# A change to a kernel

A Trainium2 kernel in raw Bass. Each change is traced through the code before it is run; then its result is given, and at the end why.

## The inputs

From the reference program:

~~~python
kernel_name = 'mk_decoder_preln_d1_seqx_r8_f0fbf6'
~~~

The reference program's inputs, by name, type and shape:

~~~text
x: float32 [4, 512, 128]
ctx_1024: float32 [4, 77, 128]
L0_attn_W_query: float32 [128, 128]
L0_attn_W_key: float32 [128, 128]
L0_attn_W_value: float32 [128, 128]
L0_xattn_fm_w: float32 [8, 8]
L0_xattn_fm_b: float32 [8]
L0_xattn_fc_w: float32 [128, 256]
L0_xattn_fc_b: float32 [128]
L0_ffn_Wqkv: float32 [6, 128, 3072]
L0_ffn_q_scale: float32 [6, 64]
L0_ffn_k_scale: float32 [6, 64]
L0_ffn_Wo: float32 [6, 1024, 128]
L0_ffn_ln_g: float32 [6, 128]
L0_ffn_ln_b: float32 [6, 128]
L0_ffn_W1: float32 [6, 128, 682]
L0_ffn_b1: float32 [6, 682]
L0_ffn_W2: float32 [6, 341, 128]
L0_ffn_b2: float32 [6, 128]
~~~

## The kernel

This version passes the check below. Parts that the changes do not touch are left out, as marked.

~~~python
from contextlib import ExitStack
import numpy as np
import concourse.bass as bass
from concourse import mybir
ALU = mybir.AluOpType
ACT = mybir.ActivationFunctionType
AX = mybir.AxisListType
F32 = mybir.dt.float32
BF16 = mybir.dt.bfloat16
I32 = mybir.dt.int32
P = 128
D = 128
BATCH, SEQ = 4, 512
GPB = SEQ // P
DEPTH = 6
NIT = DEPTH * BATCH
HEADS, DH = 16, 64
INNER = HEADS * DH
WIN = 32
PAIRS = HEADS // 2
FF = 341
FCH = [(0, 128), (128, 128), (256, FF - 256)]
CTX = 77
XH, XE, XF = 16, 8, 16
ATT_SCALE = 1.0 / float(np.sqrt(128.0))
# ... lines 26 to 32 stand in the diff
    f = np.float32
    half = np.arange(0, DH, 2, dtype=f)
    inv_freq = (f(1.0) / np.power(f(10000.0), half / f(DH))).astype(f)
    t = np.arange(SEQ, dtype=f)
    ang = (t[:, None] * inv_freq[None, :]).astype(f).astype(np.float64)
    base = ((half + f(0.4 * DH)) / f(1.4 * DH)).astype(f)
    power = ((t - SEQ // 2) / f(WIN // 2)).astype(f)
# ... lines 40 to 69 left out
def need(eng, semaphore, value):
    if isinstance(value, int) and value <= 0:
        return
    eng.wait_ge(semaphore, value)
# ... lines 74 to 81 left out
def bcast(ap, axis, n):
    u = ap.unsqueeze(axis)
    shape = list(u.shape)
    shape[axis] = n
    return u.broadcast_to(shape)
# ... lines 87 to 90 left out
        def sb(name, shape, dt=F32):
            return ctx.enter_context(nc.sbuf_tensor(name, shape, dt))
# ... lines 93 to 122 left out
def front(nc, part, a, k):
    bank, stream, skip, ident, identb, maskb, rot = (
        k[n] for n in ("bank", "stream", "skip", "ident", "identb", "maskb", "rot"))
    def sb(name, shape, dt=F32):
        return part.enter_context(nc.sbuf_tensor("front_" + name, shape, dt))
    def sem(name):
        return part.enter_context(nc.semaphore("front_" + name))
# ... lines 130 to 177 left out
    s_x, s_w, s_zero, s_bd, s_id = sem("x_in"), sem("weights_in"), sem("bd_zeroed"), sem("bd_in"), sem("ident_made")
    s_const, s_nb, s_prep, s_prepped = sem("const_ready"), sem("fmbn_ready"), sem("prep_made"), sem("prep_out")
    s_xn, s_xnT_p, s_xnT = sem("xn_ready"), sem("xnT_made"), sem("xnT_ready")
    s_qp_p, s_qp, s_va_p, s_va = sem("qp_made"), sem("qp_ready"), sem("va_made"), sem("va_ready")
    s_sc, s_nm, s_pa, s_paT_p, s_paT = sem("scores_made"), sem("max_ready"), sem("p_ready"), sem("pT_made"), sem("pT_ready")
    s_pv, s_att = sem("pv_made"), sem("att_added")
    s_cxs, s_cxT_p, s_cxT, s_zk, s_ek, s_zr, s_vx, s_kx = (
        sem(n) for n in ("cxs_ready", "cxT_made", "cxT_ready", "zk_made", "ek_ready", "zrow_ready", "vx_ready", "kx_ready"))
    s_zq, s_eq = sem("zq_made"), sem("eq_ready")
    s_xs, s_xd, s_xp, s_xm, s_xpT_p, s_xpT = (
        sem(n) for n in ("xscores_made", "xdiff_ready", "xp_ready", "xsum_ready", "xpT_made", "xpT_ready"))
    s_xav, s_xon, s_xoT_p, s_xoT, s_fc, s_xadd = (
        sem(n) for n in ("xav_made", "xon_ready", "xoT_made", "xoT_ready", "fc_made", "xatt_added"))
    s_link = sem("dve_link")
# ... lines 192 to 203 left out
    with nc.Block() as block:
        @block.sync
        def _(sp):
            for b in range(BATCH):
                sp.dma_start(stream[:, GPB * b:GPB * (b + 1), :], x_d[:, GPB * b:GPB * (b + 1), :]).then_inc(s_x, 16)
            for dst, src in consts[:7]:
                sp.dma_start(dst, src).then_inc(s_w, 16)
            sp.wait_ge(s_zero, 1)
            with nc.allow_non_contiguous_dma(reason="8 x 8 transposed blocks"):
                for h in range(XH):
                    r = slice(XE * h, XE * h + XE)
                    sp.dma_start(bd[r, r], a["L0_xattn_fm_w"].rearrange("e d -> d e")).then_inc(s_bd, 16)
        @block.gpsimd
        def _(pool):
# ... lines 218 to 226 left out
            for layer in range(DEPTH):
                for n, scl in enumerate((qscl, kscl)):
                    pool.tensor_tensor(
                        rot[:, layer, 2 * n:2 * n + 2, :].rearrange("p k (j d) -> p (k j) d", d=DH),
                        table[:, 2 * n:2 * n + 2, :].rearrange("p k (j d) -> p (k j) d", d=DH),
                        bcast(scl[:, layer, :], 1, 2 * GPB), ALU.mult).then_inc(s_const, 1)
# ... lines 233 to 336 left out
        def _(act):
            for dst, src in consts[7:]:
                act.dma_start(dst, src).then_inc(s_w, 16)
# ... lines 340 to 344 left out
            act.copy(fcT[:, :, :].rearrange("p c o -> p (c o)"), bank[0][:, 2 * P:4 * P]).then_inc(s_prepped, 1)
            act.wait_ge(s_nb, 1)
            with act.Fori(0, BATCH) as b:
                act.wait_ge(s_xnT_p, cnt(b, 2, 1))
                act.copy(xnT[:, :], bank[0][:, :]).then_inc(s_xnT, 1)
                act.wait_ge(s_qp_p, cnt(b, 1, 1))
                act.copy(qp[:, :], bank[1][:, :]).then_inc(s_qp, 1)
                act.wait_ge(s_va_p, cnt(b, 1, 1))
                act.copy(va[:, :, :].rearrange("p j d -> p (j d)"), bank[2][:, :]).then_inc(s_va, 1)
                act.copy(cxs[:, :], cx[:, b, :]).then_inc(s_cxs, 1)
                for i in range(GPB):
# ... lines 356 to 365 left out
                    act.copy(paT[:, i % 2, 0:w], tb[:, 0:w]).then_inc(s_paT, 1)
                act.wait_ge(s_cxT_p, cnt(b, 1, 1))
                act.copy(cxT[:, :], bank[2][:, 0:CTX]).then_inc(s_cxT, 1)
# ... lines 369 to 377 left out
                act.copy(xnT[:, :], bank[0][:, :]).then_inc(s_xnT, 1)
# ... lines 379 to 382 left out
                for n in range(N + 3):
# ... lines 384 to 389 left out
                    if 1 <= n < N + 1:
# ... lines 391 to 394 left out
                        act.copy(xpT[:, m % 2, :], bank[5 + m % 2][0:CTX, :]).then_inc(s_xpT, 1)
                    if n >= 3 and (n - 3) % NJ == NJ - 1:
                        g = (n - 3) // NJ
                        act.wait_ge(s_xoT_p, cnt(b, GPB, g + 1))
                        act.copy(xoT[:, :, :].rearrange("p c o -> p (c o)"), bank[1][:, 0:2 * P]).then_inc(s_xoT, 1)
        @block.vector
        def _(dve):
            links = [0]
            def link(ins, wait=True):
                links[0] += 1
                ins.then_inc(s_link, 1)
                if wait:
                    dve.wait_ge(s_link, links[0])
            dve.wait_ge(s_x, 16 * BATCH)
            dve.wait_ge(s_w, 16 * len(consts))
            with dve.Fori(0, BATCH) as b:
# ... lines 411 to 423 left out
                for i in range(GPB):
# ... lines 425 to 427 left out
                    dve.scalar_tensor_tensor(out=tile(i), in0=bank[2 * (i % 2)][:, 0:P], scalar=ainv[:, i:i + 1],
                                             in1=tile(i), op0=ALU.mult, op1=ALU.add).then_inc(s_att, 1)
# ... lines 430 to 437 left out
                dve.tensor_tensor(zrow[:, :], bank[2][0:CTX, 2 * P:3 * P], fmrow[:, :], ALU.add).then_inc(s_zr, 1)
                N = GPB * NJ
                for n in range(N + 4):
                    if n < N:
# ... lines 442 to 446 left out
                        dve.tensor_tensor(xd[:, n % 2, :].rearrange("p (h s) -> p h s", h=4), sc,
                                          bcast(xmax[:, n % 2, :], 2, CTX), ALU.subtract).then_inc(s_xd, 1)
                    if 1 <= n < N + 1:
# ... lines 450 to 452 left out
                        dve.tensor_reduce(xsum[:, g % 2, 4 * c:4 * c + 4],
                                          xp[:, m % 2, :].rearrange("p (h s) -> p h s", h=4),
                                          AX.X, ALU.add).then_inc(s_xm, 1)
                    if n >= 2 and (n - 2) % NJ == NJ - 1 and n - 2 < N:
# ... lines 457 to 462 left out
                        dve.tensor_tensor(xon[:, :, :], bank[7][:, 0:XH * XF].rearrange("p (h f) -> p h f", h=XH),
                                          bcast(xinv[:, :], 2, XF), ALU.mult).then_inc(s_xon, 1)
                    if n >= 4 and (n - 4) % NJ == NJ - 1:
                        g = (n - 4) // NJ
                        dve.wait_ge(s_fc, cnt(b, GPB, g + 1))
                        link(dve.tensor_tensor(tile(g), bank[2][:, 0:D], tile(g), ALU.add))
                        dve.tensor_tensor(tile(g), tile(g), fcb[:, :], ALU.add).then_inc(s_xadd, 1)
                dve.wait_ge(s_xadd, cnt(b, GPB, GPB))
                link(dve.tensor_copy(skip[:, bass.ds(b * GPB, GPB), :], stream[:, bass.ds(b * GPB, GPB), :]))
# ... lines 472 to 474 left out
def stack(nc, part, a, k, out):
    bank, stream, skip, ident, identb, maskb, rot = (
        k[n] for n in ("bank", "stream", "skip", "ident", "identb", "maskb", "rot"))
    def sb(name, shape, dt=F32):
# ... lines 479 to 485 stand in the diff
    w1 = sb("w1", [P, 2 * FF])
    w2 = sb("w2", [P, 3, D])
# ... lines 488 to 494 stand in the diff
    ssq = sb("ssq", [P, 2, 2 * HEADS])
    nrm = sb("nrm", [P, 2, 2 * HEADS])
    ntmp = sb("ntmp", [P, 2 * HEADS])
    qT = sb("qT", [P, PAIRS, P])
    kT = sb("kT", [P, PAIRS, WIN + SEQ])
    v_own = sb("v_own", [P, GPB, INNER])
    v_back = sb("v_back", [P, GPB, INNER])
# ... lines 502 to 509 left out
    f_x = sb("f_x", [P, GPB, D])
    f_xT = sb("f_xT", [P, SEQ + 1])
    f_n = sb("f_n", [P, GPB, D])
    f_nT = sb("f_nT", [P, SEQ])
    f_g = sb("f_g", [P, SEQ])
    f_h = sb("f_h", [P, 3, SEQ])
    st = sb("st", [P, GPB, 6])
    mv = sb("mv", [P, GPB, 2])
    lw = sb("lw", [P, 3, GPB])
    names = dict(
        zeroed="edges_zeroed", wq_in="wq_in", wk_in="wk_in", wv_in="wv_in", wo_in="wo_in", wf_in="ffn_weights_in",
        xs_r="xs_ready", xt_p="xT_made", xt_r="xT_ready", proj="proj_made", ab="cos_sin_ready", sqr="squares_ready",
# ... lines 522 to 531 stand in the diff
            self.it, self.j = it, j
        def on(self, off):
            return not isinstance(self.it, int) or 0 <= GPB * self.it + self.j + off < GPB * NIT
        def count(self, per, off, c):
            return self.it * (per * GPB) + (per * (self.j + off) + c)
        def idx(self, off):
            return (self.j + off) % GPB
        def slot(self, off):
            return (self.it * GPB + (self.j + off)) % (BATCH * GPB)
        def par(self, off):
            return (self.j + off) % 2
    def round_on(it, back):
# ... lines 544 to 550 stand in the diff
            body(it)
        with eng.Fori(2, LAST_LOOP) as it:
            body(it)
        for it in (NIT, NIT + 1):
            body(it)
    with nc.Block() as block:
        @block.sync
        def _(sp):
            def load(layer, part_no):
                w = w_d["Wqkv"][layer, :, :]
                cols = slice(INNER * part_no, INNER * (part_no + 1))
                sp.dma_start(wqkv[:, cols], w[:, cols]).then_inc(s[("wq_in", "wk_in", "wv_in")[part_no]], 16)
            def load_wo(layer):
                sp.dma_start(wo[:, :, :], w_d["Wo"][layer, :, :].rearrange("(c p) d -> p c d", p=P)).then_inc(s["wo_in"], 16)
            def load_ffn(layer):
                sp.dma_start(w1[:, :], w_d["W1"][layer, :, :]).then_inc(s["wf_in"], 16)
                w2_d = w_d["W2"][layer, :, :]
                sp.dma_start(w2[:, 0:2, :], w2_d[0:2 * P, :].rearrange("(c p) d -> p c d", p=P)).then_inc(s["wf_in"], 16)
                lo, m = FCH[2]
                sp.dma_start(w2[0:m, 2, :], w2_d[lo:lo + m, :]).then_inc(s["wf_in"], 16)
                col = lambda v, n: v.rearrange("(p o) -> p o", o=1)
                sp.dma_start(lng[:, :], col(w_d["ln_g"][layer, :], 1)).then_inc(s["wf_in"], 16)
                sp.dma_start(lnb[:, :], col(w_d["ln_b"][layer, :], 1)).then_inc(s["wf_in"], 16)
                b1 = w_d["b1"][layer, :]
                for n in range(2):
# ... lines 576 to 596 stand in the diff
        @block.tensor
        def _(pe):
            front_job = [None]
            def shared_bank(reader, value):
# ... lines 601 to 603 left out
            def transpose_x(q):
                if not q.on(1):
                    return
                shared_bank("xt_r", q.count(1, 1, 1))
                pe.wait_ge(s["xs_r"], q.count(1, 1, 1))
                pe.transpose(bank[7][:, 0:P], xs[:, q.par(1), :], ident[:, :]).then_inc(s["xt_p"], 1)
            def ffn_job(q, n):
                if not round_on(q.it, 2):
                    return
                row = q.it - 2
# ... lines 614 to 622 left out
                if n == 0:
                    pe.wait_ge(s["fx"], row + 1)
                    for c in range(GPB):
                        last = pe.transpose(b7[:, P * c:P * c + P], f_x[:, c, :], ident[:, :])
                elif n == 1:
                    pe.wait_ge(s["f1"], row + 1)
                    for c in range(GPB):
                        last = pe.transpose(b7[:, P * c:P * c + P], f_xT[:, P * c:P * c + P], ident[:, :])
                elif n == 2:
                    pe.wait_ge(s["wf_in"], weights_due(q.it, 2, DMAS_FFN))
                    pe.wait_ge(s["f3"], row + 1)
                    for c in range(GPB):
                        last = pe.transpose(b7[:, P * c:P * c + P], f_n[:, c, :], ident[:, :])
                elif n < 9:
                    c, value = (n - 3) // 2, (n - 3) % 2
                    lo, m = FCH[c]
                    if n == 3:
                        pe.wait_ge(s["f4"], row + 1)
                    col = lo if value else FF + lo
                    last = pe.matmul(b7[0:m, :], w1[:, col:col + m], f_nT[:, :], start=True, stop=True)
                else:
# ... lines 644 to 655 stand in the diff
                        need(pe, s["pT_r"], q.count(2, -4, half + 1))
                    else:
                        pe.wait_ge(s["qkT_r"], q.count(4, -2, half + 1))
                    for c in range(4):
                        pair = 4 * half + c
                        last = pe.transpose(bank[2 + half][:, P * c:P * c + P],
                                            qk_c[:, q.par(-2), kind, P * pair:P * pair + P], ident[:, :])
                    last.then_inc(s["qkT_p"], 1)
            def scores(q, half):
                b = bank[4 + half]
                if half == 0:
                    need(pe, s["av_r"], q.count(2, -4, 2))
                else:
                    need(pe, s["sub"], q.count(2, -3, 2))
# ... lines 670 to 687 left out
            def transpose_prob(q, half):
                pe.wait_ge(s["pn"], q.count(2, -3, half + 1))
                if q.on(-4):
                    pe.wait_ge(s["aT_r"], q.count(2, -4, half + 1))
                else:
                    need(pe, s["qkT_r"], q.count(4, -2, 3 + half))
# ... lines 694 to 697 left out
            def attend(q, half):
                if half == 0:
                    b = bank[6]
                    need(pe, s["av_r"], q.count(2, -4, 1))
                else:
                    b = bank[4]
                    if q.on(-2):
                        pe.wait_ge(s["sub"], q.count(2, -2, 1))
# ... lines 706 to 712 stand in the diff
                    pair = 4 * half + c
                    for w in range(4):
                        for hp in range(2):
                            half_w, wpar = w // 2, w % 2
                            r = slice(64 * half_w, 64 * half_w + 64)
                            v = (v_own if wpar else v_back)[r, j, DH * (2 * pair + hp):DH * (2 * pair + hp + 1)]
                            last = pe.matmul(b[WIN * w:WIN * w + WIN, DH * (2 * c + hp):DH * (2 * c + hp + 1)],
# ... lines 720 to 722 left out
            def transpose_att(q, half):
                pe.wait_ge(s["av_r"], q.count(2, -4, half + 1))
                if q.on(-2):
                    pe.wait_ge(s["qkT_r"], q.count(4, -2, 3 + half))
                else:
                    need(pe, s["pT_r"], q.count(2, -4, half + 1))
# ... lines 729 to 732 left out
            def out_proj(q):
                shared_bank("added", q.count(1, -4, 1))
                pe.wait_ge(s["aT_r"], q.count(2, -4, 2))
                if q.j == 0:
                    pe.wait_ge(s["wo_in"], weights_due(q.it, 1, 1))
                for c in range(PAIRS):
# ... lines 739 to 756 stand in the diff
            def body(it):
                first = Step(it, 0)
                if isinstance(it, int) and it > NIT:
                    front_job[0] = (s["added"], first.count(1, -5, 1))
                else:
                    front_job[0] = (s["xt_r"], first.count(1, 0, 1))
# ... lines 763 to 799 stand in the diff
        def _(act):
            def copy_x(q):
                if not q.on(2):
                    return
                need(act, s["xt_p"], q.count(1, 0, 1))
                act.copy(xs[:, q.par(2), :], stream[:, q.slot(2), :]).then_inc(s["xs_r"], 1)
            def shift_x(q):
# ... lines 807 to 814 stand in the diff
                kind, half = n // 2, n % 2
                act.wait_ge(s["qkT_p"], q.count(4, -2, n + 1))
                need(act, s["sc"], q.count(2, -3, 2))
                src = bank[2 + half][:, :].rearrange("p (c t) -> p c t", c=4)
                if kind == 0:
                    dst = qT[:, 4 * half:4 * half + 4, :]
                else:
                    lo = WIN + P * q.idx(-2)
                    dst = kT[:, 4 * half:4 * half + 4, lo:lo + P]
                act.copy(dst, src).then_inc(s["qkT_r"], 1)
            def store_attT(q, half):
                act.wait_ge(s["aT_p"], q.count(2, -4, half + 1))
                need(act, s["wo_p"], q.count(1, -5, 1))
                act.copy(attT[:, 4 * half:4 * half + 4, :].rearrange("p c t -> p (c t)"),
                         bank[2 + half][:, :]).then_inc(s["aT_r"], 1)
            def store_probT(q, half):
                act.wait_ge(s["pT_p"], q.count(2, -3, half + 1))
                need(act, s["av"], q.count(2, -4, 2))
                act.copy(pT[:, 4 * half:4 * half + 4, :].rearrange("p c t -> p (c t)"),
                         bank[2 + half][:, :]).then_inc(s["pT_r"], 1)
            def exponentials(q, half):
                act.wait_ge(s["sub"], q.count(2, -2, half + 1))
                need(act, s["pT_p"], q.count(2, -4, half + 1))
                act.activation(prob[:, q.par(-2), 512 * half:512 * half + 512], sdif[:, half, :],
                               ACT.Exp).then_inc(s["ex"], 1)
            def store_att(q, half):
                act.wait_ge(s["av"], q.count(2, -3, half + 1))
# ... lines 842 to 855 stand in the diff
                row = q.it - 2
                if n in (0, 1, 2, 3, 5, 7):
                    act.wait_ge(s["f_p"], row * FJOBS + (n + 1))
                if n == 0:
                    act.copy(f_xT[0:64, 0:SEQ], bank[7][0:64, :])
                    act.copy(f_xT[64:P, 1:SEQ + 1], bank[7][64:P, :]).then_inc(s["f1"], 1)
                elif n == 1:
                    act.copy(f_x[:, :, :].rearrange("p j d -> p (j d)"), bank[7][:, :]).then_inc(s["f2"], 1)
                elif n == 2:
                    act.activation(f_nT[:, :], bank[7][:, :], ACT.Identity, bias=lnb[:, 0:1],
                                   scale=lng[:, 0:1]).then_inc(s["f4"], 1)
                elif n in (3, 5, 7):
                    c = (n - 3) // 2
                    m = FCH[c][1]
                    if c > 0:
# ... lines 871 to 876 stand in the diff
                act.wait_ge(s["added"], (it - 1) * GPB)
                act.copy(f_x[:, :, :], stream[:, bass.ds(((it - 2) % BATCH) * GPB, GPB), :]).then_inc(s["fx"], 1)
            def body(it):
                copy_row(it)
# ... lines 881 to 917 stand in the diff
            rounds(act, body)
        @block.gpsimd
        def _(pool):
            def normalise(q, kind):
                pool.wait_ge(s["nr"], q.count(1, -1, 1))
                pool.wait_ge(s["rotd"], q.count(2, -1, kind + 1))
                x = qk_c[:, q.par(-1), kind, :].rearrange("p (h d) -> p h d", d=DH)
                pool.tensor_tensor(x, x, bcast(nrm[:, q.par(-1), HEADS * kind:HEADS * (kind + 1)], 2, DH),
                                   ALU.mult).then_inc(s["qkn"], 1)
            def normalise_prob(q, half):
                pool.wait_ge(s["ps"], q.count(2, -2, half + 1))
                x = prob[:, q.par(-2), 512 * half:512 * half + 512].rearrange("p (c s) -> p c s", s=64)
                pool.tensor_tensor(x, x, bcast(pinv[:, half, :], 2, 64), ALU.mult).then_inc(s["pn"], 1)
            def rotate(q, kind):
                pool.wait_ge(s["ab"], q.count(4, 0, 2 * kind + 2))
                x = qk_c[:, q.par(0), kind, :]
                pool.tensor_tensor(x, x, qk_s[:, q.par(0), kind, :], ALU.add).then_inc(s["rotd"], 1)
            def body(it):
                for j in range(GPB):
                    q = Step(it, j)
# ... lines 938 to 952 stand in the diff
            links = [0]
            def link(ins):
                links[0] += 1
                ins.then_inc(s["link"], 1)
                return links[0]
            def linked(n):
                dve.wait_ge(s["link"], n)
            norm_link = [0]
            def norm_step(q, n):
                if not q.on(-1):
                    return
                w, y = ssq[:, q.par(-1), :], nrm[:, q.par(-1), :]
                if n == 0:
                    dve.wait_ge(s["red"], q.count(4, -1, 4))
                    norm_link[0] = link(dve.tensor_scalar(w, w, 1e-24, None, ALU.max))
                    return
                linked(norm_link[0])
                if n == 1:
                    need(dve, s["qkn"], q.count(2, -3, 2))
                    norm_link[0] = link(rsqrt_guess(dve, y, w))
                    return
                ins = rsqrt_step(dve, (n - 2) % 3, y, w, ntmp[:, :])
                if n == 10:
                    ins.then_inc(s["nr"], 1)
                else:
                    norm_link[0] = link(ins)
            def score_max(q, half):
                dve.wait_ge(s["sc"], q.count(2, -2, half + 1))
                b = bank[4 + half][:, :].rearrange("p (c s) -> p c s", s=64)
                return link(dve.tensor_reduce(smax[:, half, :], b, AX.X, ALU.max))
            def score_sub(q, half, after):
                linked(after)
                need(dve, s["ex"], q.count(2, -3, half + 1))
                b = bank[4 + half][:, :].rearrange("p (c s) -> p c s", s=64)
                dve.tensor_tensor(sdif[:, half, :].rearrange("p (c s) -> p c s", s=64), b,
                                  bcast(smax[:, half, :], 2, 64), ALU.subtract).then_inc(s["sub"], 1)
            def prob_sum(q, half):
                dve.wait_ge(s["ex"], q.count(2, -2, half + 1))
                x = prob[:, q.par(-2), 512 * half:512 * half + 512].rearrange("p (c s) -> p c s", s=64)
                return link(dve.tensor_reduce(psm[:, half, :], x, AX.X, ALU.add))
            def prob_inv(q, half, after):
                linked(after)
                need(dve, s["pn"], q.count(2, -3, half + 1))
                dve.reciprocal(pinv[:, half, :], psm[:, half, :]).then_inc(s["ps"], 1)
            def add_attention(q):
                dve.wait_ge(s["wo_p"], q.count(1, -4, 1))
                x = stream[:, q.slot(-4), :]
                dve.tensor_tensor(x, bank[7][:, 0:D], x, ALU.add).then_inc(s["added"], 1)
            def cos_part(q, n):
                kind, half = n // 2, n % 2
                dve.wait_ge(s["sqr"], q.count(4, 0, n + 1))
                need(dve, s["qkT_p"], q.count(4, -2, 2 * kind + 2))
                dve.tensor_tensor(
                    qk_c[:, q.par(0), kind, 512 * half:512 * half + 512].rearrange("p (h d) -> p h d", d=DH),
                    bank[n % 2][:, :].rearrange("p (h d) -> p h d", d=DH),
                    bcast(table(q, 2 * kind), 1, 8), ALU.mult)
            def sin_part(q, n):
                kind, half = n // 2, n % 2
                b = bank[n % 2][:, :].rearrange("p (h r d) -> p h r d", r=2, d=DH // 2)
                dst = qk_s[:, q.par(0), kind, 512 * half:512 * half + 512].rearrange("p (h r d) -> p h r d", r=2, d=DH // 2)
                dve.tensor_tensor(dst[:, :, ::-1, :], b,
                                  bcast(table(q, 2 * kind + 1).rearrange("p (r d) -> p r d", r=2), 1, 8),
                                  ALU.mult).then_inc(s["ab"], 1)
            def table(q, kind):
                layer = q.it // BATCH
                lo = (layer * 4 + kind) * (GPB * DH) + q.j * DH
                flat = rot[:, :, :, :].rearrange("p l k n -> p (l k n)")
                return flat[:, lo:lo + DH] if isinstance(lo, int) else flat[:, bass.ds(lo, DH)]
            def square_sum(q, n):
                dve.wait_ge(s["sqr"], q.count(4, 0, n + 1))
                dve.tensor_reduce(ssq[:, q.par(0), 8 * n:8 * n + 8],
                                  sq[:, n % 2, :].rearrange("p (h d) -> p h d", d=DH),
                                  AX.X, ALU.add).then_inc(s["red"], 1)
            def ffn_norm(it):
# ... lines 1027 to 1029 left out
                def chain(ins, wait=True):
                    n = link(ins)
                    if wait:
                        linked(n)
                layer_norm_tiles(dve, chain, lambda j: f_x[:, j, :], st, mv, lw[:, 0, :], lw[:, 1, :], lw[:, 2, :],
                                 lambda j: f_n[:, j, :], lambda ins: ins.then_inc(s["f3"], 1))
            def ffn_job(q, n):
                if not round_on(q.it, 2):
                    return
                row = q.it - 2
                if n in (4, 6, 8):
                    c = (n - 3) // 2
                    m = FCH[c][1]
                    dve.wait_ge(s["f_p"], row * FJOBS + (n + 1))
                    dve.wait_ge(s["fg"], row * 3 + (c + 1))
                    dve.scalar_tensor_tensor(out=f_h[0:m, c, :], in0=bank[7][0:m, :], scalar=b1c[0:m, c:c + 1],
                                             in1=f_g[0:m, :], op0=ALU.add, op1=ALU.mult).then_inc(s["fh"], 1)
# ... lines 1047 to 1101 stand in the diff
            rounds(dve, body)
            dve.wait_ge(s["fadd"], NIT)
            dve.tensor_tensor(skip[:, :, :], skip[:, :, :], stream[:, :, :], ALU.add).then_inc(s["sum_r"], 1)
_INS = ['x', 'ctx_1024', 'L0_attn_W_query', 'L0_attn_W_key', 'L0_attn_W_value', 'L0_xattn_fm_w', 'L0_xattn_fm_b',
# ... lines 1106 to 1127 left out
~~~

## The check

Each version is built for the chip and then run in the instruction-level simulator with its race detector on. The run must end, and the outputs must be finite and agree with the reference within bounds. A version can fail by a data race, a semaphore race, a deadlock, NaN or inf, wrong values, a read of memory that it has not written, or a refusal by the build. The simulator fills memory that was never written with NaN and refuses most reads of bytes that still belong to an earlier tile.

## Change 1, to the kernel above

~~~diff
--- before.py
+++ after.py
@@ -26,7 +26,7 @@
 NEG = -1e30
 RSQRT_MAGIC = float(0x5F3759DF)
 LN_EPS = 1e-5
-FFN_STEPS = [[0, 1], [2, 3, 4], [5, 6, 7, 8], [9]]
+FFN_PLACES = {(0, 2): 0, (0, 3): 1, (1, 2): 2, (1, 3): 3, (1, 4): 4, (1, 5): 5, (2, 0): 6, (2, 1): 7, (2, 2): 8, (2, 3): 9}
 FJOBS = 10
 DMAS_FFN = 10
 def rotary_tables():
@@ -479,7 +479,7 @@
         return part.enter_context(nc.sbuf_tensor(name, shape, dt))
     def sem(name):
         return part.enter_context(nc.semaphore(name))
-    xT = sb("xT", [P, WIN + SEQ + 1])
+    xT = sb("xT", [P, SEQ + 1])
     xs = sb("xs", [P, 2, D])
     wqkv = sb("wqkv", [P, 3 * INNER])
     wo = sb("wo", [P, PAIRS, D])
@@ -488,7 +488,6 @@
     lng = sb("lng", [P, 1])
     lnb = sb("lnb", [P, 1])
     b1c = sb("b1c", [P, 6])
-    b2b = sb("b2b", [P, D])
     sq = sb("sq", [P, 2, 512])
     qk_c = sb("qk_c", [P, 2, 2, INNER])
     qk_s = sb("qk_s", [P, 2, 2, INNER])
@@ -522,10 +521,10 @@
         red="square_sums_ready", nr="norms_ready", rotd="rotated", qkn="qk_normed", v_r="values_ready",
         qkT_p="qkT_made", qkT_r="qkT_ready", sc="scores_made", sub="scores_read", ex="exp_ready", ps="prob_sums_ready",
         pn="prob_normed", pT_p="probT_made", pT_r="probT_ready", av="av_made", av_r="att_ready", aT_p="attT_made",
-        aT_r="attT_ready", wo_p="attn_out_made", added="attn_added", misc="shared_bank_read", fx="ffn_x_ready",
+        aT_r="attT_ready", wo_p="attn_out_made", added="attn_added", fx="ffn_x_ready",
         f_p="ffn_made", f1="ffn_shifted_ready", f2="ffn_shiftedT_ready", f3="ffn_normed", f4="ffn_normedT_ready",
-        fg="ffn_gate_ready", fh="ffn_hidden_ready", fadd="ffn_added", link="dve_chain", flink="dve_ffn_chain",
-        sum_r="out_summed", stored="out_stored", adp="att_add_done")
+        fg="ffn_gate_ready", fh="ffn_hidden_ready", fadd="ffn_added", link="dve_chain",
+        sum_r="out_summed", stored="out_stored")
     s = {key: sem(name) for key, name in names.items()}
     class Step:
         def __init__(self, it, j):
@@ -544,7 +543,12 @@
         return not isinstance(it, int) or 0 <= it - back < NIT
     def weights_due(it, back, dmas):
         return ((it - back) // BATCH + 1) * (16 * dmas)
+    shifted = [sem(f"values_shifted_{j}") for j in range(GPB)]
+    def need_shifted(eng, q, off):
+        row, j = (q.j + off) // GPB, (q.j + off) % GPB
+        need(eng, shifted[j], (q.it + (row + 1)) * (16 if j == 0 else 32))
     w_d = {n: a["L0_ffn_" + n] for n in ("Wqkv", "Wo", "ln_g", "ln_b", "W1", "b1", "W2", "b2")}
+    NPROJ = 6
     LAST_LOOP = NIT
     def rounds(eng, body):
         for it in (0, 1):
@@ -576,21 +580,35 @@
                     sp.dma_start(b1c[:, 3 * n:3 * n + 2],
                                  b1[FF * n:FF * n + 2 * P].rearrange("(c p) -> p c", p=P)).then_inc(s["wf_in"], 16)
                     sp.dma_start(b1c[0:m, 3 * n + 2:3 * n + 3], col(b1[FF * n + lo:FF * n + lo + m], 1)).then_inc(s["wf_in"], 16)
-                sp.dma_start(b2b[:, :], w_d["b2"][layer:layer + 1, :].broadcast_to([P, D])).then_inc(s["wf_in"], 16)
+                sp.dma_start(w2[m:m + 1, 2, :], w_d["b2"][layer:layer + 1, :]).then_inc(s["wf_in"], 16)
             with nc.allow_non_contiguous_dma(reason="bias columns"):
                 for n in range(3):
                     load(0, n)
                 load_wo(0)
                 load_ffn(0)
+                def shift_values(it, j):
+                    q = Step(it, j)
+                    sp.wait_ge(s["v_r"], q.count(2, 0, 2))
+                    if j > 0:
+                        sp.dma_start(v_back[0:WIN, j, :], v_own[P - WIN:P, j - 1, :]).then_inc(shifted[j], 16)
+                    sp.dma_start(v_back[WIN:P, j, :], v_own[0:P - WIN, j, :]).then_inc(shifted[j], 16)
+                def layer_rows(layer):
+                    g = BATCH * GPB * layer
+                    for row in range(BATCH):
+                        for j in range(GPB):
+                            if layer > 0 and row == 1 and j == 0:
+                                sp.wait_ge(s["wo_p"], g)
+                                load_wo(layer)
+                            shift_values(BATCH * layer + row, j)
+                            if layer > 0 and row == 1 and j == 3:
+                                sp.wait_ge(s["fadd"], BATCH * layer)
+                                load_ffn(layer)
+                layer_rows(0)
                 for layer in range(1, DEPTH):
-                    g = BATCH * GPB * layer
                     for n in range(3):
-                        sp.wait_ge(s["proj"], 8 * (g - 1) + (2, 4, 8)[n])
+                        sp.wait_ge(s["proj"], NPROJ * (BATCH * GPB * layer - 1) + 2 * n + 2)
                         load(layer, n)
-                    sp.wait_ge(s["wo_p"], g)
-                    load_wo(layer)
-                    sp.wait_ge(s["fadd"], BATCH * layer)
-                    load_ffn(layer)
+                    layer_rows(layer)
             sp.wait_ge(s["sum_r"], 1)
             sp.dma_start(out.rearrange("b (j p) d -> p (b j) d", p=P), skip[:, :, :]).then_inc(s["stored"], 16)
             sp.wait_ge(s["stored"], 16)
@@ -644,12 +662,15 @@
                     pe.wait_ge(s["fh"], row * 3 + 3)
                     for t in range(GPB):
                         for c, (lo, m) in enumerate(FCH):
+                            m += c == 2
                             last = pe.matmul(b7[:, P * t:P * t + P], f_h[0:m, c, P * t:P * t + P], w2[0:m, c, :],
                                              start=(c == 0), stop=(c == 2))
                 last.then_inc(s["f_p"], 1)
-            def transpose_qk(q):
-                for n in range(4):
-                    kind, half = n // 2, n % 2
+            def ffn_place(q, place):
+                if (q.j, place) in FFN_PLACES:
+                    ffn_job(q, FFN_PLACES[q.j, place])
+            def transpose_qk(q, kind):
+                for half in range(2):
                     if half == 0:
                         pe.wait_ge(s["qkn"], q.count(2, -2, kind + 1))
                     if kind == 0:
@@ -706,7 +727,8 @@
                     else:
                         pe.wait_ge(s["av_r"], q.count(2, -4, 2))
                 pe.wait_ge(s["pT_r"], q.count(2, -3, half + 1))
-                pe.wait_ge(s["v_r"], q.count(4, -3, 3 + half))
+                pe.wait_ge(s["v_r"], q.count(2, -3, half + 1))
+                need_shifted(pe, q, -3)
                 pe.nop(nofuse=True)
                 j = q.idx(-3)
                 for c in range(4):
@@ -739,18 +761,16 @@
                     last = pe.matmul(bank[7][:, 0:D], attT[:, c, :], wo[:, c, :], start=(c == 0), stop=(c == PAIRS - 1))
                 last.then_inc(s["wo_p"], 1)
             def project(q, n):
-                part_no = min(n // 2, 2)
-                if q.j == 0 and n % 2 == 0 and n < 6:
+                part_no = n // 2
+                if q.j == 0 and n % 2 == 0:
                     pe.wait_ge(s[("wq_in", "wk_in", "wv_in")[part_no]], weights_due(q.it, 0, 1))
                 if n < 2:
                     if n == 0:
                         pe.wait_ge(s["xt_r"], q.count(1, 0, 1))
-                    need(pe, s["v_r"], q.count(4, -1, 3 + n))
-                elif n < 6:
+                    need(pe, s["v_r"], q.count(2, -1, 1 + n))
+                else:
                     pe.wait_ge(s["ab"], q.count(4, 0, n - 1))
-                else:
-                    pe.wait_ge(s["v_r"], q.count(4, 0, n - 5))
-                lo = P * q.j + (0 if n >= 6 else WIN)
+                lo = P * q.j
                 col = INNER * part_no + 512 * (n % 2)
                 pe.matmul(bank[n % 2][:, :], xT[:, lo:lo + P], wqkv[:, col:col + 512],
                           start=True, stop=True).then_inc(s["proj"], 1)
@@ -763,37 +783,44 @@
                 for j in range(GPB):
                     q = Step(it, j)
                     if q.on(-2):
-                        transpose_qk(q)
-                    ffn_job(q, FFN_STEPS[j][0])
+                        transpose_qk(q, 0)
+                    ffn_place(q, 0)
+                    if q.on(0):
+                        project(q, 0)
+                        project(q, 1)
+                    ffn_place(q, 1)
+                    if q.on(-2):
+                        transpose_qk(q, 1)
+                    ffn_place(q, 2)
+                    if q.on(0):
+                        project(q, 2)
+                    if q.on(-2):
+                        scores(q, 0)
+                    if q.on(0):
+                        project(q, 3)
+                    if q.on(-2):
+                        scores(q, 1)
                     if q.on(-4):
                         transpose_att(q, 0)
                         transpose_att(q, 1)
-                    if q.on(-2):
-                        scores(q, 0)
-                        scores(q, 1)
-                    if q.on(-4):
-                        out_proj(q)
+                    transpose_x(q)
+                    if q.on(0):
+                        project(q, 4)
                     if q.on(-3):
                         transpose_prob(q, 0)
                         transpose_prob(q, 1)
-                    if len(FFN_STEPS[j]) > 1:
-                        ffn_job(q, FFN_STEPS[j][1])
+                    if q.on(0):
+                        project(q, 5)
+                    if q.on(-4):
+                        out_proj(q)
+                    ffn_place(q, 3)
                     if q.on(-3):
                         attend(q, 0)
-                    transpose_x(q)
-                    if q.on(0):
-                        for n in range(4):
-                            project(q, n)
-                    if len(FFN_STEPS[j]) > 2:
-                        ffn_job(q, FFN_STEPS[j][2])
+                    ffn_place(q, 4)
                     if q.on(-3):
                         attend(q, 1)
-                    if q.on(0):
-                        for n in range(4, 8):
-                            project(q, n)
-                    if len(FFN_STEPS[j]) > 3:
-                        ffn_job(q, FFN_STEPS[j][3])
-            pe.wait_ge(s["zeroed"], 3)
+                    ffn_place(q, 5)
+            pe.wait_ge(s["zeroed"], 5)
             transpose_x(Step(0, -1))
             rounds(pe, body)
         @block.scalar
@@ -807,8 +834,8 @@
                 if not q.on(1):
                     return
                 act.wait_ge(s["xt_p"], q.count(1, 1, 1))
-                need(act, s["proj"], q.count(8, -2, 8))
-                lo = WIN + P * q.idx(1)
+                need(act, s["proj"], q.count(NPROJ, -2, NPROJ))
+                lo = P * q.idx(1)
                 act.copy(xT[0:64, lo:lo + P], bank[7][0:64, 0:P])
                 act.copy(xT[64:P, lo + 1:lo + 1 + P], bank[7][64:P, 0:P]).then_inc(s["xt_r"], 1)
             def store_qkT(q, n):
@@ -842,14 +869,14 @@
                 need(act, s["aT_p"], q.count(2, -4, half + 1))
                 act.copy(att[:, 512 * half:512 * half + 512], bank[6 if half == 0 else 4][:, :]).then_inc(s["av_r"], 1)
             def squares(q, n):
-                act.wait_ge(s["proj"], q.count(8, 0, n + 1))
+                act.wait_ge(s["proj"], q.count(NPROJ, 0, n + 1))
                 need(act, s["red"], q.count(4, 0, n - 1))
                 act.activation(sq[:, n % 2, :], bank[n % 2][:, :], ACT.Square).then_inc(s["sqr"], 1)
             def store_values(q, n):
-                act.wait_ge(s["proj"], q.count(8, 0, 5 + n))
+                act.wait_ge(s["proj"], q.count(NPROJ, 0, 5 + n))
                 need(act, s["av"], q.count(2, -4, 2))
-                dst = v_own if n < 2 else v_back
-                act.copy(dst[:, q.idx(0), 512 * (n % 2):512 * (n % 2) + 512], bank[n % 2][:, :]).then_inc(s["v_r"], 1)
+                need_shifted(act, q, -3)
+                act.copy(v_own[:, q.idx(0), 512 * n:512 * n + 512], bank[n % 2][:, :]).then_inc(s["v_r"], 1)
             def ffn_job(q, n):
                 if not round_on(q.it, 2):
                     return
@@ -871,6 +898,9 @@
                         act.wait_ge(s["fh"], row * 3 + c)
                     act.activation(f_g[0:m, :], bank[7][0:m, :], ACT.Gelu,
                                    bias=b1c[0:m, 3 + c:4 + c]).then_inc(s["fg"], 1)
+            def ffn_place(q, place):
+                if (q.j, place) in FFN_PLACES:
+                    ffn_job(q, FFN_PLACES[q.j, place])
             def copy_row(it):
                 if not round_on(it, 2):
                     return
@@ -881,37 +911,44 @@
                 for j in range(GPB):
                     q = Step(it, j)
                     if q.on(-2):
-                        for n in range(4):
-                            store_qkT(q, n)
-                    ffn_job(q, FFN_STEPS[j][0])
+                        store_qkT(q, 0)
+                        store_qkT(q, 1)
+                    ffn_place(q, 0)
+                    if q.on(0):
+                        squares(q, 0)
+                        squares(q, 1)
+                    ffn_place(q, 1)
+                    if q.on(-2):
+                        store_qkT(q, 2)
+                        store_qkT(q, 3)
+                    ffn_place(q, 2)
+                    if q.on(0):
+                        squares(q, 2)
+                        squares(q, 3)
                     if q.on(-4):
                         store_attT(q, 0)
                         store_attT(q, 1)
+                    shift_x(q)
+                    if q.on(0):
+                        store_values(q, 0)
                     if q.on(-3):
                         store_probT(q, 0)
                         store_probT(q, 1)
                     if q.on(-2):
                         exponentials(q, 0)
+                    if q.on(0):
+                        store_values(q, 1)
+                    if q.on(-2):
                         exponentials(q, 1)
-                    if len(FFN_STEPS[j]) > 1:
-                        ffn_job(q, FFN_STEPS[j][1])
+                    ffn_place(q, 3)
                     if q.on(-3):
                         store_att(q, 0)
-                    shift_x(q)
-                    if q.on(0):
-                        for n in range(4):
-                            squares(q, n)
-                    if len(FFN_STEPS[j]) > 2:
-                        ffn_job(q, FFN_STEPS[j][2])
+                    ffn_place(q, 4)
                     if q.on(-3):
                         store_att(q, 1)
-                    if q.on(0):
-                        for n in range(4):
-                            store_values(q, n)
-                    if len(FFN_STEPS[j]) > 3:
-                        ffn_job(q, FFN_STEPS[j][3])
+                    ffn_place(q, 5)
                     copy_x(q)
-            act.wait_ge(s["zeroed"], 3)
+            act.wait_ge(s["zeroed"], 5)
             copy_x(Step(0, -2))
             copy_x(Step(0, -1))
             shift_x(Step(0, -1))
@@ -938,15 +975,17 @@
                     if q.on(-1):
                         normalise(q, 0)
                         normalise(q, 1)
-                    if q.on(-2):
-                        normalise_prob(q, 0)
-                        normalise_prob(q, 1)
                     if q.on(0):
                         rotate(q, 0)
                         rotate(q, 1)
-            pool.memset(xT[:, 0:WIN + 1], 0.0).then_inc(s["zeroed"], 1)
+                    if q.on(-2):
+                        normalise_prob(q, 0)
+                        normalise_prob(q, 1)
+            pool.memset(xT[:, 0:1], 0.0).then_inc(s["zeroed"], 1)
             pool.memset(kT[:, :, 0:WIN], 0.0).then_inc(s["zeroed"], 1)
             pool.memset(f_xT[:, 0:1], 0.0).then_inc(s["zeroed"], 1)
+            pool.memset(v_back[0:WIN, 0, :], 0.0).then_inc(s["zeroed"], 1)
+            pool.memset(f_h[:, 2, :], 1.0).then_inc(s["zeroed"], 1)
             rounds(pool, body)
         @block.vector
         def _(dve):
@@ -1047,55 +1086,54 @@
                 elif n == 9:
                     dve.wait_ge(s["f_p"], row * FJOBS + (n + 1))
                     x = stream[:, bass.ds((row % BATCH) * GPB, GPB), :]
-                    linked(link(dve.tensor_tensor(x, bank[7][:, :].rearrange("p (j d) -> p j d", d=D), x, ALU.add)))
-                    dve.tensor_tensor(x, x, bcast(b2b[:, :], 1, GPB), ALU.add).then_inc(s["fadd"], 1)
+                    dve.tensor_tensor(x, bank[7][:, :].rearrange("p (j d) -> p j d", d=D), x, ALU.add).then_inc(s["fadd"], 1)
+            def ffn_place(q, place):
+                if (q.j, place) in FFN_PLACES:
+                    ffn_job(q, FFN_PLACES[q.j, place])
             def body(it):
                 links[0] = 0
                 for j in range(GPB):
                     q = Step(it, j)
                     norm_step(q, 0)
-                    ffn_job(q, FFN_STEPS[j][0])
                     norm_step(q, 1)
-                    if q.on(-2):
-                        m0 = score_max(q, 0)
-                        norm_step(q, 2)
-                        score_sub(q, 0, m0)
-                        norm_step(q, 3)
-                        m1 = score_max(q, 1)
-                        norm_step(q, 4)
-                        score_sub(q, 1, m1)
-                    else:
-                        for n in range(2, 5):
-                            norm_step(q, n)
-                    norm_step(q, 5)
-                    if q.on(-4):
-                        add_attention(q)
-                    norm_step(q, 6)
-                    if len(FFN_STEPS[j]) > 1:
-                        ffn_job(q, FFN_STEPS[j][1])
-                    norm_step(q, 7)
-                    if q.on(-2):
-                        p0 = prob_sum(q, 0)
-                        norm_step(q, 8)
-                        p1 = prob_sum(q, 1)
-                        norm_step(q, 9)
-                        prob_inv(q, 0, p0)
-                        norm_step(q, 10)
-                        prob_inv(q, 1, p1)
-                    else:
-                        for n in range(8, 11):
-                            norm_step(q, n)
+                    ffn_place(q, 0)
+                    for n in range(2):
+                        if q.on(0):
+                            cos_part(q, n)
+                        norm_step(q, 2 + 3 * n)
+                        if q.on(0):
+                            sin_part(q, n)
+                        norm_step(q, 3 + 3 * n)
+                        if q.on(0):
+                            square_sum(q, n)
+                        norm_step(q, 4 + 3 * n)
+                    ffn_place(q, 1)
+                    for n in range(8, 11):
+                        norm_step(q, n)
+                    ffn_place(q, 2)
                     if q.on(0):
-                        for n in range(4):
+                        for n in range(2, 4):
                             cos_part(q, n)
                             sin_part(q, n)
                             square_sum(q, n)
-                    if len(FFN_STEPS[j]) > 2:
-                        ffn_job(q, FFN_STEPS[j][2])
+                    if q.on(-2):
+                        m0 = score_max(q, 0)
+                        score_sub(q, 0, m0)
+                        m1 = score_max(q, 1)
+                        score_sub(q, 1, m1)
+                        p0 = prob_sum(q, 0)
+                    if q.on(-4):
+                        add_attention(q)
+                    if q.on(-2):
+                        prob_inv(q, 0, p0)
+                    ffn_place(q, 3)
+                    if q.on(-2):
+                        p1 = prob_sum(q, 1)
+                        prob_inv(q, 1, p1)
+                    ffn_place(q, 4)
+                    ffn_place(q, 5)
                     if j == 0:
                         ffn_norm(it)
-                    if len(FFN_STEPS[j]) > 3:
-                        ffn_job(q, FFN_STEPS[j][3])
                 if links[0]:
                     linked(links[0])
                     dve.sem_inc(s["link"], -links[0])
~~~

### Trace

1. Hunks in order.
- `FFN_STEPS` becomes `FFN_PLACES`: jobs 0,1 in j=0; 2–5 in j=1; 6–9 in j=2.
- `xT` shrinks to SEQ+1 = 513 columns; `b2b` and unused semaphore names go.
- New `shifted[0..3]`, `need_shifted`, `NPROJ = 6`.
- SP: b2 goes to `w2[85:86, 2, :]`; SBUF-to-SBUF DMAs fill `v_back` from `v_own`; weight loads sit among them.
- PE: job 9 uses 86 rows for c=2; `transpose_qk` per kind; `attend` waits on `v_r` (2 per tile) and `shifted`; 6 projections; new order.
- ACT: `proj` counts at 6; `store_values` writes `v_own` only; new order.
- POOL: `rotate` before `normalise_prob`; memsets of `v_back[0:32,0]` and `f_h[:,2,:]`; `zeroed` reaches 5.
- DVE: the bias add goes; new order.

2. Constants and shapes. `load_ffn` issues w1, w2 twice, lng, lnb, 2×2 b1c and b2: 10, equal to `DMAS_FFN`. `project` reads `xT` columns 128j..128j+127. `shift_x` writes up to column 384+1+127 = 512, inside the shape. Column 0 is memset; five memsets match the two waits for 5. Job 9 reads `f_h[0:86,2]`: DVE writes rows 0:85, row 85 keeps 1.0, and `w2[85,2]` holds b2, so the bias enters through the matmul. The new DMAs are plain fp32 SBUF copies with partitions in dim 0.

3. Write g = 4·it + j. `need_shifted(pe, q, -3)`: step g=3 gives row 0, j 0, value 16; step g=4 gives row −1, j 1, value (1+0)·32 = 32; step g=98 gives tile 95, j 3, value 24·32 = 768, which 24 rows of two DMAs reach. For ACT the same call names tile g−3, whose first DMA reads `v_own[96:128, j-1]`, the slot of tile g−4 that `store_values` overwrites. For j=3 it names `shifted[0]` of the same row, and tile g−4's own shift finished earlier by the wait made in step g−1. The write-after-read closes there.

4. Can `shifted[j]` be met by a wrong increment? The next row's DMAs wait on `v_r` ≥ 2(g+4)+2. That store follows ACT's wait `av` ≥ 2g+2, and `attend` of tile g already waited for the full count. So earlier waits and the reads of `v_back` precede the refill. Only multiples of the full 16 or 32 are waited on.

5. SP blocking. `wo_p` ≥ 16L needs `out_proj` of tile 16L−1 in step 16L+3, after `project(5)` of that step; `attend` in steps up to 16L+2 needs shifts of tiles below 16L, and row 0's shifts are issued before the wait. `fadd` ≥ 4L needs job 9 at it = 4L+1, j=2 (step 16L+6). SP stands there after shifting tile 16L+7, whose stores come after that job. The new FFN weights are first needed by job 2 at step 16L+9. The `proj` waits 6(16L−1)+2,4,6 are met in step 16L−1, and the last shift of the layer needs only `v_r` of that step. No cycle on SP.

6. Is there a cycle within a step? Follow step g in steady state. PE `transpose_qk(0)` needs `qkn` of g−2 (POOL, step g−1) and `pT_r` of g−4 (ACT, step g−1). `project(0,1)` need `xt_r` from `shift_x` in step g−1. `transpose_qk(1)` needs `store_qkT(0,1)`, first on ACT. `project(2)` needs `ab` from DVE `sin_part(0)`, which needs `squares(0)`. The printed waits of `scores` are on counts from step g−1; its lines 670–687 are left out. `transpose_att` needs `qkT_r` 3,4, stored before `squares(2)`. `project(4)` needs `ab` 3, after `squares(2)`. `transpose_prob` needs `pn` of g−3 (POOL, end of step g−1) and `aT_r` from `store_attT`. `exponentials(0)` needs `sub` from DVE, after the cos parts. `prob_sum(0)` precedes `add_attention`; `exponentials(0)` follows `store_probT`, which needs only PE's `transpose_prob`. `attend(0)` needs `pT_r`, `v_r` of g−3 and its shift. Each wait points backwards.

7. FFN places. At (1,3) job 3 goes to ACT after `exponentials(1)`, which needs `score_sub(1)`, earlier on DVE. At (1,4) job 4 is read by DVE after `prob_inv(1)`. At (2,0) job 6 is read by DVE before `cos_part`, needing `fg` from job 5 in (1,5). At (2,1) job 7 waits `fh` ≥ 3row+2 from job 6. At (2,2) job 8 needs ACT's job 7, which follows `squares(0,1)`. `ffn_norm` at the end of j=0 follows ACT job 1 at (0,3) and precedes job 2 at (1,2). The bodies of `shared_bank` and the head of PE `ffn_job` (601–603, 614–622) are left out, as are 1027–1029.

8. `stream` order. `copy_x` at it−1... takes tile g+2 at the end of ACT step g. Job 9 of row r adds at it = r+2, j=2. Row r+4 uses the same slots; its tile 0 is copied at the end of step (r+3, j=2). ACT there has waited on job results `f_p` of row r+1, and PE's later bank-7 users follow the DVE read of job 9. That order runs through `shared_bank`, whose job-9 entry is among the left-out lines. `copy_row` still waits `added` ≥ 4(it−1).

9. Banks 0/1. `project(n≥2)` waits `ab` ≥ n−1, after DVE's cos and sin reads, which follow `sqr`. `project(0,1)` of the next tile wait `v_r` 1+n of g−1, the stores from the same bank. ACT `squares(n)` and DVE `cos_part(n)` on one bank are separated by `sqr`. Closed by counts.

10. Banks 4/5/6 and 2/3. `scores(0)` waits `av_r` of g−4 half 1, the bank-4 read in step g−1. `attend(1)` waits `sub` of g−2 half 0. Banks 2/3 pass qk0, qk1, att, prob, each waiting on the prior store. `store_qkT` waits `sc` of g−3 before overwriting `qT`.

11. `xT` overwrite. `shift_x` in step g writes tile g+1's columns and one beyond, waiting `proj` ≥ 6(g−2)+6. Column lo+128 belongs to tile g+2's slot, last read by g−2: covered. Tile g reads up to column lo−1 only. For idx 0 nothing touches column 0 on partitions 64–127.

12. POOL and DVE buffers. `rotate` g writes `qk_c` after `ab`; `cos_part` waits `qkT_p` of g−2 with 2·kind+2, made earlier in the same step for both kinds. `qk_s` parity g was read by `rotate` of g−2, which precedes `normalise` of g−2 and hence `qkT_p`. `ssq`/`nrm` for g−1 use the other parity from `square_sum` of g; `square_sum` g overwrites the parity read by norm steps of step g−1, ended by `nr`, seen through `qkn` and `qkT_p`. `psm` half 0 rewritten in step g+1 after `prob_inv` of step g: `ex` follows `pT_p` of an older tile only, but DVE link waits on later instructions lie between. `smax` and `pinv` keep their waits. `prob` parity: `exponentials` waits `pT_p` of g−4.

13. `f_h` memset against DVE's first write: DVE waits `f_p`, after PE's `zeroed` wait. The `v_back[0:32,0]` memset is disjoint from the DMA to rows 32:128. Values: `v_back` row p holds token p−32, zero before the row start, as the zero-padded projection gave.

14. Weighing. No certain fault emerged from the printed lines. The riskiest new access is the SP shift reading `v_own` while ACT refills it and PE reads `v_back`; `need_shifted(act, q, -3)` and the `av` wait in `store_values` close it. Residual risk lies in bank-7 handovers under left-out lines. The forecast is a pass.

Verdict before the run: it passes the check (chance of passing: 66 in 100).

### Result

The version passed the check.

## Why change 1 passed

A near version failed with a semaphore race:

~~~text
SemaphoreRace: Activation (I-4516) waits for semaphore $189 values_shifted >= 16, which can be met by SP (I-1163) (incremented it to 16) and also by SP (I-1169) (incremented it to 80): on hardware the wait may pass after either.
~~~

From that version to this one (the hunks that bear on the fault; one other is left out):

~~~diff
--- before.py
+++ after.py
@@ -544,7 +544,8 @@
     def weights_due(it, back, dmas):
         return ((it - back) // BATCH + 1) * (16 * dmas)
-    def values_shifted(q, off):
+    shifted = [sem(f"values_shifted_{j}") for j in range(GPB)]
+    def need_shifted(eng, q, off):
         row, j = (q.j + off) // GPB, (q.j + off) % GPB
-        return (q.it + row) * (16 * (2 * GPB - 1)) + 16 * (1 + 2 * j)
+        need(eng, shifted[j], (q.it + (row + 1)) * (16 if j == 0 else 32))
     w_d = {n: a["L0_ffn_" + n] for n in ("Wqkv", "Wo", "ln_g", "ln_b", "W1", "b1", "W2", "b2")}
     NPROJ = 6
@@ -590,15 +591,15 @@
                     sp.wait_ge(s["v_r"], q.count(2, 0, 2))
                     if j > 0:
-                        sp.dma_start(v_back[0:WIN, j, :], v_own[P - WIN:P, j - 1, :]).then_inc(s["shift"], 16)
-                    sp.dma_start(v_back[WIN:P, j, :], v_own[0:P - WIN, j, :]).then_inc(s["shift"], 16)
+                        sp.dma_start(v_back[0:WIN, j, :], v_own[P - WIN:P, j - 1, :]).then_inc(shifted[j], 16)
+                    sp.dma_start(v_back[WIN:P, j, :], v_own[0:P - WIN, j, :]).then_inc(shifted[j], 16)
                 def layer_rows(layer):
                     g = BATCH * GPB * layer
                     for row in range(BATCH):
                         for j in range(GPB):
-                            shift_values(BATCH * layer + row, j)
                             if layer > 0 and row == 1 and j == 0:
                                 sp.wait_ge(s["wo_p"], g)
                                 load_wo(layer)
-                            if layer > 0 and row == 2 and j == 0:
+                            shift_values(BATCH * layer + row, j)
+                            if layer > 0 and row == 1 and j == 3:
                                 sp.wait_ge(s["fadd"], BATCH * layer)
                                 load_ffn(layer)
@@ -728,5 +729,5 @@
                 pe.wait_ge(s["pT_r"], q.count(2, -3, half + 1))
                 pe.wait_ge(s["v_r"], q.count(2, -3, half + 1))
-                pe.wait_ge(s["shift"], values_shifted(q, -3))
+                need_shifted(pe, q, -3)
                 pe.nop(nofuse=True)
                 j = q.idx(-3)
@@ -875,5 +876,5 @@
                 act.wait_ge(s["proj"], q.count(NPROJ, 0, 5 + n))
                 need(act, s["av"], q.count(2, -4, 2))
-                need(act, s["shift"], values_shifted(q, -3))
+                need_shifted(act, q, -3)
                 act.copy(v_own[:, q.idx(0), 512 * n:512 * n + 512], bank[n % 2][:, :]).then_inc(s["v_r"], 1)
             def ffn_job(q, n):
~~~

The weak place is the new SP shift from `v_own` to `v_back`, where several DMAs are in flight at once. The Trainium skill, "DMA: Bandwidth & Descriptors", states the rule: completion is not first-in first-out per issuing engine, so a later DMA's increments can fill an earlier one's count, and each in-flight slot needs its own semaphore.

The near version counted all shifts on `s["shift"]`. Tile 0 brings it to 16, tile 1 to 32 and 48, tile 2 to 64 and 80. In step 3 `values_shifted(q, -3)` is 16. By then ACT has raised `v_r` to 6, so SP may have issued all five DMAs. I-4516 is likely that wait in `store_values`; I-1163 is likely tile 0's DMA and I-1169 tile 2's second.

This version increments `shifted[j]`, and `need_shifted` waits for the slot's full total, `16 if j == 0 else 32` per row. Slot j is next incremented for tile g+4, behind `sp.wait_ge(s["v_r"], q.count(2, 0, 2))`, which is 2g+10. That store follows ACT's own wait on the slot in step g+3 and `need(act, s["av"], q.count(2, -4, 2))`, which is 2g+2 and follows PE's wait in `attend`. No later row can meet either wait. A chip run is not run.

The trace in hindsight. Step 4 decided it; its counts and those of steps 3 and 5 recount correctly.

Step 11, "Tile g reads up to column lo−1 only", fails at the wrap: with lo = 0, tile g reads columns 384–511, still disjoint. For lo = 384, column 512 is in no tile's slot.

Step 12, "`ex` follows `pT_p` of an older tile only", is false. In step g+1 `store_probT` waits for `pT_p` of tile g−2 before `exponentials`; that follows `pn`, hence `ps` from step g's `prob_inv`. This chain protects `psm`.

Step 6, `store_probT` "needs only PE's `transpose_prob`", overstates: it also has `need(act, s["av"], q.count(2, -4, 2))`, which `attend` meets in step g−1, so that wait points backwards too.

Steps 6, 7 and 8 rested on left-out lines (`scores`, `shared_bank`, `ffn_norm`). The pass settles those doubts for the simulator only.

To carry over. When a change adds repeated DMAs into rotating slots, check for each wait which DMAs may already be issued on that semaphore. Each of them that the wait value does not count, and the slot's next DMA, must be ordered after the wait or after the increments that the wait counts.
